# Routed-expert output buffers moved out of `m.xn` into spare `m.rows` and `m.silu` space, with one more layer-1 batch of shared-FFN work held until after the experts

A Trainium2 kernel in raw Bass, reviewed for correctness before it was run.

## The reference

~~~python
import numpy as np
import jax
import jax.numpy as jnp
def _softmax(x, axis=-1):
    return jax.nn.softmax(x, axis=axis)
def _gelu(x):
    return jax.nn.gelu(x, approximate=True)
def _silu(x):
    return jax.nn.silu(x)
def _sigmoid(x):
    return jax.nn.sigmoid(x)
def _layernorm(x, axis=-1, eps=1e-05):
    m = jnp.mean(x, axis=axis, keepdims=True)
    v = jnp.var(x, axis=axis, keepdims=True)
    return (x - m) / jnp.sqrt(v + eps)
def _scatter_add(tgt, idx, src, axis=0):
    return tgt.at[idx].add(src)
def _segment_sum(src, seg, n):
    return jax.ops.segment_sum(src, seg, n)
kernel_name = 'mk_macaron_d1_jaxref_r4_fb561a'
def setup_inputs(seed: int=0):
    np.random.seed(seed)
    _w = jnp.asarray
    def _L0_attn_setup():
        import jax, jax.numpy as jnp
        import numpy as np
        HEADS = 16
        key = jax.random.key(seed)
        k1, k2, k3 = jax.random.split(key, 3)
        B, N, C = (4, 1024, 256)
        x = jax.random.normal(k1, (B, N, C), dtype=jnp.float32)
        w_qkv = jax.random.normal(k2, (3 * C, C), dtype=jnp.float32) * C ** (-0.5)
        w_proj = jax.random.normal(k3, (C, C), dtype=jnp.float32) * C ** (-0.5)
        b_proj = jnp.zeros((C,), dtype=jnp.float32)
        return {'x': x, 'w_qkv': w_qkv, 'w_proj': w_proj, 'b_proj': b_proj}
    _L0_attn_in = _L0_attn_setup()
    def _L0_ffn_setup():
        import jax, jax.numpy as jnp
        import numpy as np
        DIM = 256
        E = 16
        TOPK = 2
        G = 4
        TOPK_G = 2
        INTER = 128
        N_SHARED = 2
        ROUTE_SCALE = 1.0
        def _gate(xf, gate_w, gate_b):
            scores = xf @ gate_w.T
            scores = jax.nn.softmax(scores.astype(jnp.float32), axis=-1)
            orig = scores
            scores = scores + gate_b
            T = xf.shape[0]
            sg = scores.reshape(T, G, E // G)
            group_scores = jax.lax.top_k(sg, 2)[0].sum(-1)
            _, gidx = jax.lax.top_k(group_scores, TOPK_G)
            keep = jax.nn.one_hot(gidx, G).sum(axis=1) > 0
            sg = jnp.where(keep[:, :, None], sg, -jnp.inf)
            scores = sg.reshape(T, E)
            _, idx = jax.lax.top_k(scores, TOPK)
            weights = jnp.take_along_axis(orig, idx, axis=1)
            weights = (weights * ROUTE_SCALE).astype(xf.dtype)
            return (weights, idx)
        key = jax.random.key(seed)
        ks = jax.random.split(key, 16)
        s = lambda fan_in: 1.0 / np.sqrt(fan_in)
        inp = {'x': jax.random.normal(ks[0], (4, 256, DIM), dtype=jnp.float32), 'gate_w': jax.random.normal(ks[1], (E, DIM), dtype=jnp.float32) * s(DIM), 'gate_b': jnp.zeros((E,), dtype=jnp.float32), 'We1': jax.random.normal(ks[2], (E, DIM, INTER), dtype=jnp.float32) * s(DIM), 'be1': jnp.zeros((E, INTER), dtype=jnp.float32), 'We2': jax.random.normal(ks[3], (E, INTER, DIM), dtype=jnp.float32) * s(INTER), 'be2': jnp.zeros((E, DIM), dtype=jnp.float32), 'We3': jax.random.normal(ks[4], (E, DIM, INTER), dtype=jnp.float32) * s(DIM), 'be3': jnp.zeros((E, INTER), dtype=jnp.float32), 'ws1': jax.random.normal(ks[5], (DIM, N_SHARED * INTER), dtype=jnp.float32) * s(DIM), 'bs1': jnp.zeros((N_SHARED * INTER,), dtype=jnp.float32), 'ws2': jax.random.normal(ks[6], (N_SHARED * INTER, DIM), dtype=jnp.float32) * s(N_SHARED * INTER), 'bs2': jnp.zeros((DIM,), dtype=jnp.float32), 'ws3': jax.random.normal(ks[7], (DIM, N_SHARED * INTER), dtype=jnp.float32) * s(DIM), 'bs3': jnp.zeros((N_SHARED * INTER,), dtype=jnp.float32)}
        return inp
    _L0_ffn_in = _L0_ffn_setup()
    _d = {'L0_attn_x': _L0_attn_in['x'], 'L0_attn_w_qkv': _L0_attn_in['w_qkv'], 'L0_attn_w_proj': _L0_attn_in['w_proj'], 'L0_attn_b_proj': _L0_attn_in['b_proj'], 'L0_ffn_gate_w': _L0_ffn_in['gate_w'], 'L0_ffn_gate_b': _L0_ffn_in['gate_b'], 'L0_ffn_We1': _L0_ffn_in['We1'], 'L0_ffn_be1': _L0_ffn_in['be1'], 'L0_ffn_We2': _L0_ffn_in['We2'], 'L0_ffn_be2': _L0_ffn_in['be2'], 'L0_ffn_We3': _L0_ffn_in['We3'], 'L0_ffn_be3': _L0_ffn_in['be3'], 'L0_ffn_ws1': _L0_ffn_in['ws1'], 'L0_ffn_bs1': _L0_ffn_in['bs1'], 'L0_ffn_ws2': _L0_ffn_in['ws2'], 'L0_ffn_bs2': _L0_ffn_in['bs2'], 'L0_ffn_ws3': _L0_ffn_in['ws3'], 'L0_ffn_bs3': _L0_ffn_in['bs3']}
    _x0 = _d['L0_attn_x']
    _d['L0_attn_x'] = jax.random.normal(jax.random.fold_in(jax.random.key(seed), 1), (8, 1024, 256), dtype=_x0.dtype)
    del _x0
    return _d
def reference(L0_attn_x, L0_attn_w_qkv, L0_attn_w_proj, L0_attn_b_proj, L0_ffn_gate_w, L0_ffn_gate_b, L0_ffn_We1, L0_ffn_be1, L0_ffn_We2, L0_ffn_be2, L0_ffn_We3, L0_ffn_be3, L0_ffn_ws1, L0_ffn_bs1, L0_ffn_ws2, L0_ffn_bs2, L0_ffn_ws3, L0_ffn_bs3):
    def _L0_attn_ref(x, w_qkv, w_proj, b_proj):
        import jax, jax.numpy as jnp
        import numpy as np
        HEADS = 16
        B, N, C = x.shape
        H = HEADS
        D = C // H
        qkv = x @ w_qkv.T
        q, k, v = jnp.split(qkv, 3, axis=-1)
        def to_bhdn(t):
            return t.reshape(B, N, H, D).transpose(0, 2, 3, 1)
        q = jax.nn.relu(to_bhdn(q))
        k = jax.nn.relu(to_bhdn(k))
        v = to_bhdn(v)
        eps = jnp.finfo(q.dtype).eps
        ksum = k.sum(axis=-1)
        z = 1.0 / (jnp.einsum('bhd,bhdn->bhn', ksum, q) + eps)
        context = jnp.einsum('bhdn,bhen->bhde', v, k)
        out = jnp.einsum('bhde,bhen->bhdn', context, q)
        out = out * z[:, :, None, :]
        out = out.transpose(0, 3, 1, 2).reshape(B, N, C)
        return out @ w_proj.T + b_proj
    def _L0_ffn_ref(x, gate_w, gate_b, We1, be1, We2, be2, We3, be3, ws1, bs1, ws2, bs2, ws3, bs3):
        import jax, jax.numpy as jnp
        import numpy as np
        DIM = 256
        E = 16
        TOPK = 2
        G = 4
        TOPK_G = 2
        INTER = 128
        N_SHARED = 2
        ROUTE_SCALE = 1.0
        def _gate(xf, gate_w, gate_b):
            scores = xf @ gate_w.T
            scores = jax.nn.softmax(scores.astype(jnp.float32), axis=-1)
            orig = scores
            scores = scores + gate_b
            T = xf.shape[0]
            sg = scores.reshape(T, G, E // G)
            group_scores = jax.lax.top_k(sg, 2)[0].sum(-1)
            _, gidx = jax.lax.top_k(group_scores, TOPK_G)
            keep = jax.nn.one_hot(gidx, G).sum(axis=1) > 0
            sg = jnp.where(keep[:, :, None], sg, -jnp.inf)
            scores = sg.reshape(T, E)
            _, idx = jax.lax.top_k(scores, TOPK)
            weights = jnp.take_along_axis(orig, idx, axis=1)
            weights = (weights * ROUTE_SCALE).astype(xf.dtype)
            return (weights, idx)
        shape = x.shape
        xf = x.reshape(-1, DIM)
        weights, idx = _gate(xf, gate_w, gate_b)
        combine = (jax.nn.one_hot(idx, E, dtype=xf.dtype) * weights[..., None]).sum(1)
        h1 = jnp.einsum('td,edi->tei', xf, We1) + be1
        h3 = jnp.einsum('td,edi->tei', xf, We3) + be3
        h = jax.nn.silu(h1) * h3
        yo = jnp.einsum('tei,eid->ted', h, We2) + be2
        y = jnp.einsum('te,ted->td', combine, yo)
        z = jax.nn.silu(xf @ ws1 + bs1) * (xf @ ws3 + bs3) @ ws2 + bs2
        return (y + z).reshape(shape)
    x = L0_attn_x
    x = x + 0.5 * _L0_ffn_ref(_layernorm(x, axis=-1), L0_ffn_gate_w, L0_ffn_gate_b, L0_ffn_We1, L0_ffn_be1, L0_ffn_We2, L0_ffn_be2, L0_ffn_We3, L0_ffn_be3, L0_ffn_ws1, L0_ffn_bs1, L0_ffn_ws2, L0_ffn_bs2, L0_ffn_ws3, L0_ffn_bs3)
    x = x + _L0_attn_ref(_layernorm(x, axis=-1), L0_attn_w_qkv, L0_attn_w_proj, L0_attn_b_proj)
    x = x + 0.5 * _L0_ffn_ref(_layernorm(x, axis=-1), L0_ffn_gate_w, L0_ffn_gate_b, L0_ffn_We1, L0_ffn_be1, L0_ffn_We2, L0_ffn_be2, L0_ffn_We3, L0_ffn_be3, L0_ffn_ws1, L0_ffn_bs1, L0_ffn_ws2, L0_ffn_bs2, L0_ffn_ws3, L0_ffn_bs3)
    return x
_drawn_inputs = setup_inputs
def setup_inputs(seed=0):
    import zlib
    import numpy as np
    out = dict(_drawn_inputs(seed))
    spreads = {'L0_attn_b_proj': (0.0, 0.1),
     'L0_ffn_gate_b': (0.0, 0.1),
     'L0_ffn_be1': (0.0, 0.556),
     'L0_ffn_be2': (0.0, 0.343),
     'L0_ffn_be3': (0.0, 0.547),
     'L0_ffn_bs1': (0.0, 0.1),
     'L0_ffn_bs2': (0.0, 0.1),
     'L0_ffn_bs3': (0.0, 0.1)}
    factors = {}
    for name, (base, spread) in spreads.items():
        noise = np.random.default_rng([zlib.crc32(name.encode()), seed]).standard_normal(out[name].shape)
        drawn = base * np.exp(spread * noise) if base else spread * noise
        out[name] = jnp.asarray(drawn.astype(out[name].dtype))
    for name, factor in factors.items():
        out[name] = (out[name] * factor).astype(out[name].dtype)
    return out
~~~

## The kernel before

This version passed the check below.

Parts that the change does not touch are left out, as marked.

~~~python
from contextlib import ExitStack
import numpy as np
import concourse.bass as bass
from concourse import mybir
FP32, BF16 = mybir.dt.float32, mybir.dt.bfloat16
I32, U32 = mybir.dt.int32, mybir.dt.uint32
ALU, ACT, AX = mybir.AluOpType, mybir.ActivationFunctionType, mybir.AxisListType
P = 128
BATCHES, SEQ, C = 8, 1024, 256
TOKENS = BATCHES * SEQ
NT = SEQ // P
KC = C // P
E, GROUPS, INTER = 16, 4, 128
STRIP = 32
STRIPS = P // STRIP
PER_GROUP = E // GROUPS
SHARED = 2 * INTER
HALF = SEQ // 2
HEADS, HD = 16, 16
CH = P // HD
LN_EPS = 1e-5
EPS = float(np.finfo(np.float32).eps)
ROW = C + 3
REGION = TOKENS + P
TILES = 2 * TOKENS // P + E - 1
SPARE = E * REGION
SPARE_TILES = TILES - 2 * TOKENS // P
XG_ROWS = SPARE + SPARE_TILES * P
TQ = P * 2
BE2, BS2 = 0, E * C
BPROJ = BS2 + C
NBIAS = BPROJ + C
SLOTS = 8
YSLOTS = 3
RB = 3
XS = 3
EARLY = 3
PIECES = 2
FSLOTS = 6
PIECE = NT * C // PIECES
LAYERS = 2
PAIRS = NT // 2
class Names:
    pass
def wait(eng, sem, count):
    if count > 0:
        eng.wait_ge(sem, count)
def apart(eng, passed):
    eng.sem_inc(passed, 1)
class Chain:
    def __init__(self, eng, sem):
        self.eng, self.sem, self.n = eng, sem, 0
    def did(self, ins):
        self.n += 1
        ins.then_inc(self.sem, 1)
    def settle(self):
        self.eng.wait_ge(self.sem, self.n)
    def then(self, ins):
        self.did(ins)
        self.settle()
def allocate(nc, ctx):
    m = Names()
    def sb(name, shape, dt=FP32):
        return ctx.enter_context(nc.sbuf_tensor(name, shape, dt))
# ... lines 65 to 67 left out
    m.b13 = sb("b13", [P, 2 * INTER])
    m.tile_b13 = sb("tile_b13", [P, 2, TILES])
    m.scores = m.tile_b13[:, :, :].rearrange("p n t -> p (n t)")[:, 0:2 * P]
    m.bias_rows = sb("bias_rows", [P, C], BF16)
    m.be2 = sb("be2", [P, E * C])
    m.gate_w = sb("gate_w", [P, KC, STRIP])
    m.gate_b = sb("gate_b", [P, E])
# ... lines 75 to 92 left out
    m.minus_half = sb("minus_half", [P, NT])
    m.pad = sb("pad", [P, ROW])
    m.rows = sb("rows", [P, 2 * NT * ROW])
    m.xnT = sb("xnT", [P, KC, SEQ])
    m.work = m.be2[:, 0:4 * HALF]
    m.stat = sb("stat", [P, NT, 6])
    m.mv = sb("mv", [P, NT, 2])
# ... lines 100 to 146 left out
    m.pad_to = sb("pad_to", [P, E], I32)
    m.rev_of = sb("rev_of", [P, TILES])
    m.is_expert = sb("is_expert", [P, TILES])
    m.rf = sb("rf", [P, SLOTS, 2])
    m.half_bs2 = sb("half_bs2", [P, C])
    m.rdest = sb("rdest", [P, SLOTS], U32)
    m.xn = sb("xn", [P, NT, C])
    m.att = sb("att", [P, NT * ROW + 2 * TQ])
    m.qT_sb = m.att[:, 0:4 * C].rearrange("p (k n) -> p k n", k=2)
    m.prod_q = m.att[:, 4 * C:6 * C]
# ... lines 157 to 162 left out
    m.bank = [ctx.enter_context(nc.psum_tensor(f"bank{i}", [P, 512], FP32)) for i in range(8)]
    m.xs = [part.rearrange("p (i r) -> p i r", i=NT)
            for part in (m.rows[:, 0:NT * ROW], m.rows[:, NT * ROW:2 * NT * ROW], m.att[:, 0:NT * ROW],
                         m.w13[:, 0:NT * ROW], m.w13[:, NT * ROW:2 * NT * ROW])]
    spare = 2 * NT * ROW + KC * SEQ
    small = m.w13[:, spare:spare + 11 * NT]
    m.own = Names()
    m.own.stat, m.own.mv, m.own.ve, m.own.rstd, m.own.nmr = m.stat, m.mv, m.ve, m.rstd, m.nmr
    m.early = Names()
    m.early.stat = small[:, 0:6 * NT].rearrange("p (i k) -> p i k", i=NT)
    m.early.mv = small[:, 6 * NT:8 * NT].rearrange("p (i k) -> p i k", i=NT)
    m.early.ve, m.early.rstd, m.early.nmr = (small[:, k * NT:(k + 1) * NT] for k in (8, 9, 10))
    m.xnTs = [part.rearrange("p (c n) -> p c n", c=KC)
              for part in (m.xn[:, :, :].rearrange("p i c -> p (i c)"), m.xnT[:, :, :].rearrange("p c n -> p (c n)"),
                           m.w_att[:, :], m.w2[:, 0:KC * SEQ], m.w2[:, KC * SEQ:2 * KC * SEQ],
                           m.w13[:, 2 * NT * ROW:2 * NT * ROW + KC * SEQ], m.w13[:, NT * ROW:NT * ROW + KC * SEQ],
                           m.w13[:, 0:KC * SEQ])]
    m.yf = [buf[:, n * 2 * PIECE:(n + 1) * 2 * PIECE].rearrange("p (k n) -> p k n", k=2)
            for buf, count in ((m.rows, 2), (m.w13, 4)) for n in range(count)]
    def part(at, n, width):
        return m.rows[:, at:at + n * width].rearrange("p (n w) -> p n w", n=n)
    m.rin = part(0, SLOTS, ROW)
    m.rT = part(SLOTS * ROW, RB, C)
    m.rgT = part(SLOTS * ROW + RB * C, RB, P)
    m.rw13 = m.att[:, 0:RB * KC * C].rearrange("p (n w) -> p n w", n=RB)
    m.rsilu = m.att[:, RB * KC * C:RB * (KC * C + P)].rearrange("p (n w) -> p n w", n=RB)
    m.ry = m.xn
    m.table = m.att[0:1, NT * ROW:NT * ROW + 2 * TQ].bitcast(I32)
    m.gT = m.work.rearrange("p (g m n) -> p g m n", g=2, m=2)
    m.silu = sb("silu", [P, 2, HALF])
    m.kq = m.work.rearrange("p (i n) -> p i n", i=NT)
    m.ylq = m.rows[:, 0:YSLOTS * 4 * C].rearrange("p (s k n) -> p s k n", s=YSLOTS, k=2)
    m.m_sb = m.rows[:, YSLOTS * 4 * C:YSLOTS * 4 * C + KC * C].rearrange("p (c n) -> p c n", c=KC)
    m.ksum_part = m.rows[:, YSLOTS * 4 * C + KC * C:YSLOTS * 4 * C + 2 * KC * C].rearrange("p (h n) -> p h n", h=2)
    return m
PARTS = 6 * BATCHES + 1
LEAD = (0, EARLY)
FIRST = ((0, 5, 9, 14, 18, 23, 27, 32, 37), (0, 5, 9, 14, 18, 23))
HELD = ((44, 46, 48), (35, *range(37, PARTS)))
TAIL = tuple(tuple(n for n in range(FIRST[L][-1], PARTS) if n not in HELD[L]) for L in range(LAYERS))
UPS, DOWNS = (4 * 7 + 2, 4 * 14), (PAIRS * 7 + 2, PAIRS * 14)
HELD_UP, HELD_DOWN = ((7, 2), (14, 0)), ((7, 1), (14, 0))
BIASED = (7, 6, 0, 1, 2, 3, 4, 5)
def held_ahead(n):
    return HELD[1][n + 3 if n else 0:n + 4]
def buffer_of(r):
    L, b = divmod(r, BATCHES)
    if L and b < EARLY:
        return XS + b % 2
    return (b - LEAD[L]) % XS
def rows_sent(r):
    return 16 * 2 * NT * sum(buffer_of(q) == buffer_of(r) for q in range(r + 1))
def user_of(r, place):
    return max([q for q in range(r) if place(q) == place(r)], default=None)
def slots_of(r):
    return r % BATCHES % XS
def xnT_of(r):
    L, b = divmod(r, BATCHES)
    return (3, 4, 5, 6, 7, 0, 1, 2)[b] if L else b % XS
def early(r):
    return BATCHES <= r < BATCHES + EARLY
def early_in(b, step):
    e, late = divmod(b - 1 - step, 2)
    return BATCHES + e if not late and 0 <= e < EARLY else None
def part_of(n):
    if n == 0:
        return 0, "up", 0
    b, k = divmod(n - 1, 6)
    return ((b, "up", 1), (b, "up", 2), (b, "down", 0), (b, "up", 3), (b + 1, "up", 0), (b, "down", 1))[k]
def slot_uses(L, n):
    return len(range(n, TILES * (L + 1), SLOTS))
def program(nc, m, d, sem):
    s = Names()
# ... lines 236 to 252 left out
    s.pads_ready, s.padded, s.table_ready = sem("pads_ready"), sem("padded"), sem("table_ready")
    s.bs2_in, s.be2_in, s.bias_added = sem("bs2_in"), sem("be2_in"), sem("bias_added")
    s.rows_ready, s.is_expert_ready = sem("rows_ready"), sem("is_expert_ready")
    s.tile_b13_ready, s.tile_b13_copied = sem("tile_b13_ready"), sem("tile_b13_copied")
    s.scattered = [sem(f"scattered{k}") for k in range(XS + 2)]
    s.rT_ready, s.rT_copied, s.rw13_copied = sem("rT_ready"), sem("rT_copied"), sem("rw13_copied")
    s.rh_ready, s.rsilu_ready, s.rgated_ready = sem("rh_ready"), sem("rsilu_ready"), sem("rgated_ready")
    s.ry_ready, s.ry_scaled, s.rmeta_ready = sem("ry_ready"), sem("ry_scaled"), sem("rmeta_ready")
    s.rows_in = [sem(f"rows_in{n}") for n in range(SLOTS)]
    s.rows_out = [sem(f"rows_out{n}") for n in range(SLOTS)]
    s.combined, s.a_stats_ready, s.a_rstd_ready = sem("combined"), sem("a_stats_ready"), sem("a_rstd_ready")
    s.a_nmr_ready, s.a_xn_half = sem("a_nmr_ready"), sem("a_xn_half")
# ... lines 265 to 307 left out
    with nc.Block() as block:
        @block.sync
        def _(sp):
# ... lines 311 to 313 left out
            def pads(L):
# ... lines 315 to 318 left out
                for start in starts:
                    sp.dma_start(d.xg[bass.ds(start, P), :], m.pad[:]).then_inc(s.padded, 16)
            def load_rows(L):
                sp.wait_ge(s.is_expert_ready, L + 1)
# ... lines 323 to 325 left out
                for i in range(TILES):
                    t = L * TILES + i
                    if i == SLOTS:
                        sp.wait_ge(s.y_ready, DOWNS[L])
                        sp.dma_start(m.be2[:, 0:E * C // 2], be2[0:E * C // 2].rearrange("(o c) -> o c", o=1)
                                     .to_broadcast([P, E * C // 2])).then_inc(s.be2_in, 16)
                    wait(sp, s.rT_ready, t + 1 - SLOTS)
                    wait(sp, s.rmeta_ready, t + 1 - SLOTS)
                    apart(sp, s.passed)
                    row = sp.value_load(m.table[0:1, TQ + i:TQ + i + 1], min_val=0, max_val=XG_ROWS - P)
                    sp.dma_start(m.rin[:, t % SLOTS, :], d.xg[bass.ds(row, P), :]).then_inc(s.rows_in[t % SLOTS], 16)
            def all_routed(L):
                for n in range(SLOTS):
                    sp.wait_ge(s.rows_out[n], 16 * slot_uses(L, n))
            be2 = d.biases[BE2:BE2 + E * C]
            yv = d.yt.rearrange("(k b p j) c -> b p k (j c)", k=2, b=BATCHES, p=P)
# ... lines 342 to 393 left out
        def _(pe):
            def transpose(r, n):
                g, c = divmod(n, KC)
                pe.wait_ge(s.xn_half, 2 * r + g + 1)
                wait(pe, s.xT_copied, 4 * r + n if r else n // 2 * 2)
                if n == 0:
                    wait(pe, s.rank_read, r - 1)
# ... lines 401 to 426 left out
            def up(r, u, between):
# ... lines 428 to 434 left out
                if (r, u) in HELD_UP:
                    pe.wait_ge(s.rgated_ready, TILES * (r // BATCHES + 1))
                    pe.wait_ge(s.ry_scaled, TILES * (r // BATCHES + 1))
                for k in range(2):
                    ws, bank, ready = ((m.ws1, h1_ps[mi], s.h1_ready), (m.ws3, h3_ps[mi], s.h3_ready))[k]
# ... lines 440 to 445 left out
            def down(r, g, between):
# ... lines 447 to 449 left out
                if (r, g) in HELD_DOWN:
                    pe.wait_ge(s.ry_scaled, TILES * (r // BATCHES + 1))
                for j in range(2):
                    wait(pe, s.y_added, PAIRS * r + 2 * g + j - 1)
# ... lines 454 to 469 left out
            def rank(r):
                ranks = ranks_of(r)
                pe.wait_ge(s.sel_ready, r + 1)
                if not early(r):
                    pe.wait_ge(s.xT_copied, 4 * (r + 1 if r % BATCHES == BATCHES - 1 else r + 2))
                nc.tensor.matmul(ranks, m.before[:], m.sel[:].rearrange("p i e -> p (i e)"), start=True, stop=False)
                for i in range(NT):
# ... lines 477 to 546 left out
            def experts(L):
                pe.wait_ge(s.tile_b13_copied, L + 1)
                if L:
                    pe.wait_ge(s.experts_in, 16 * (len(expert_loads) + 2))
                pe.wait_ge(s.gated_ready, UPS[L])
                pe.wait_ge(s.y_added, DOWNS[L])
                for i in range(-2, TILES + 2):
                    t = L * TILES + i
                    if routed(i + 2):
                        a = t + 2
                        pe.wait_ge(s.rows_in[a % SLOTS], 16 * (a // SLOTS) + 16)
                        wait(pe, s.rT_copied, a - 1)
                        for c in range(KC):
# ... lines 560 to 562 left out
                    if routed(i):
                        pe.wait_ge(s.rw13_copied, t + 1)
                        pe.wait_ge(s.rT_copied, t + 1)
                        wait(pe, s.rgated_ready, t + 1 - RB)
                        for n in range(2):
                            for c in range(KC):
# ... lines 569 to 573 left out
                    if routed(i - 2):
                        y = t - 2
                        e = expert_at(i - 2)
                        pe.wait_ge(s.rgated_ready, y + 1)
                        wait(pe, s.ry_scaled, y + 1 - RB)
                        nc.tensor.matmul(ry_ps[y % RB][:, 0:C], m.rgT[:, y % RB, :],
                                         m.w2[:, bass.ds(e, C)], start=True, stop=True).then_inc(s.ry_ready, 1)
            def a_transpose(b, n):
                g, c = divmod(n, KC)
                pe.wait_ge(s.a_xn_half, 2 * b + g + 1)
                wait(pe, s.a_xT_copied, 4 * b + n - (b == 0))
                if b == 0 and n == 0:
                    pe.wait_ge(s.rT_copied, TILES)
                if n == 0 and early_in(b - 1, 0) is not None:
                    pe.wait_ge(s.xT_copied, 4 * early_in(b - 1, 0) + 4)
# ... lines 589 to 592 left out
            def keys(b, i):
                pe.wait_ge(s.a_xT_copied, 4 * b + (2 if i < PAIRS else 4))
                wait(pe, s.k_copied, NT * b + i - 1)
                if b == 0 and i == 0:
# ... lines 597 to 691 left out
            for b in range(BATCHES):
# ... lines 693 to 718 left out
                for p in range(PAIRS):
# ... lines 720 to 722 left out
                    if more:
                        a_transpose(b + 1, p)
                    else:
                        transpose(BATCHES + EARLY, p)
                if more:
# ... lines 728 to 735 left out
            experts(1)
            for n in HELD[1]:
                shared(1, n)
        @block.scalar
        def _(act):
            def normalise(r, tiles=range(NT)):
                b, own, last_user = r % BATCHES, tiles_of(r), user_of(r, buffer_of)
                act.wait_ge(s.nmr_ready, r + 1)
                if last_user is not None:
                    act.wait_ge(s.scattered[buffer_of(r)], rows_sent(last_user))
                if r == BATCHES + EARLY:
                    act.wait_ge(s.combined, BATCHES * PAIRS)
                if r == BATCHES + EARLY + 1:
                    act.wait_ge(s.ay_ready, BATCHES * PAIRS)
                for i in tiles:
                    last = nc.scalar.activation(m.xs[buffer_of(r)][:, i, 0:C], m.xres[:, b, i, :], ACT.Identity,
                                                bias=own.nmr[:, i:i + 1], scale=own.rstd[:, i:i + 1])
                    if i % PAIRS == PAIRS - 1:
                        last.then_inc(s.xn_half, 1)
            def copy_xT(r, n):
                g, c = divmod(n, KC)
                act.wait_ge(s.xT_ready, 4 * r + n + 1)
                if XS <= r < BATCHES:
                    act.wait_ge(s.h3_ready, 4 * (r - XS) + 4)
                elif r == BATCHES + EARLY:
                    act.wait_ge(s.scattered[XS + 1], rows_sent(BATCHES + 1))
                elif r == BATCHES + EARLY + 1:
                    act.wait_ge(s.scattered[XS], rows_sent(BATCHES + 2))
                if r > BATCHES + EARLY:
                    act.wait_ge(s.ay_ready, BATCHES * PAIRS)
                nc.scalar.copy(m.xnTs[xnT_of(r)][:, c, g * HALF:(g + 1) * HALF], xT_of(r, n)[:]).then_inc(s.xT_copied, 1)
            def shared(L, n):
                b, kind, u = part_of(n)
                if b == BATCHES or kind == "down":
                    return
                mi = u % 2
                act.wait_ge(s.h1_ready, 4 * (L * BATCHES + b) + u + 1)
                nc.scalar.activation(m.silu[:, mi, :], h1_ps[mi][:], ACT.Silu,
                                     bias=m.bs1[:, mi:mi + 1]).then_inc(s.silu_ready, 1)
            def exponentials(r):
                act.wait_ge(s.shift_ready, r + 1)
                nc.scalar.activation(m.ex[:], m.sh[:], ACT.Exp).then_inc(s.exp_ready, 1)
            def meta(r):
                b = r % BATCHES
                xs = m.xs[buffer_of(r)]
                act.wait_ge(s.sel_ready, r + 1)
                nc.scalar.copy(xs[:, :, C:C + 1], m.tok[:, b, :].rearrange("p (i o) -> p i o", o=1))
                nc.scalar.copy(xs[:, :, C + 1:C + 3], m.rr[:].rearrange("p k i -> p i k")).then_inc(s.meta_written, 1)
            def route(L):
                for b in range(LEAD[L], BATCHES):
                    r = L * BATCHES + b
                    more = b + 1 < BATCHES
                    n, end = FIRST[L][b - LEAD[L]:b - LEAD[L] + 2]
                    if r == 0:
                        normalise(1, range(PAIRS))
                        exponentials(0)
                        shared(0, n)
                        normalise(1, range(PAIRS, NT))
                        shared(0, n + 1)
                        copy_xT(1, 0)
                        shared(0, n + 2)
                        for j in range(1, 4):
# ... lines 798 to 841 left out
            def experts(L):
                act.wait_ge(s.tile_b13_copied, L + 1)
                act.wait_ge(s.experts_in, 16 * (len(expert_loads) + 2 * L))
                for i in range(-2, TILES):
                    t = L * TILES + i
                    if routed(i + 2):
                        a = t + 2
                        act.wait_ge(s.rT_ready, a + 1)
                        wait(act, s.rh_ready, a + 1 - RB)
                        nc.scalar.copy(m.rT[:, a % RB, :], rT_ps[a % 2][:, 0:C]).then_inc(s.rT_copied, 1)
                        nc.scalar.copy(m.rw13[:, a % RB, :].rearrange("p (c n) -> p c n", c=KC),
                                       w13[:, :, bass.ds(expert_at(i + 2), C)]).then_inc(s.rw13_copied, 1)
                    if routed(i):
                        act.wait_ge(s.rh_ready, t + 1)
                        wait(act, s.rgated_ready, t + 1 - RB)
                        nc.scalar.activation(m.rsilu[:, t % RB, :], rh_ps[t % RB][:, 0:P], ACT.Silu,
                                             bias=m.tile_b13[:, 0, i:i + 1]).then_inc(s.rsilu_ready, 1)
# ... lines 859 to 904 left out
            for h in range(2):
                act.dma_start(x_tiles(0, h * PAIRS, PAIRS), x0_in[:, h * PIECE:(h + 1) * PIECE]
                              ).then_inc(s.x_first if h == 0 else s.x_in[0], 16)
            for dst, src in ffn_loads:
                act.dma_start(dst, src).then_inc(s.weights_in, 16)
# ... lines 910 to 976 left out
        def _(dve):
            TT, TR = nc.vector.tensor_tensor, nc.vector.tensor_reduce
# ... lines 979 to 1016 left out
            def slots(r):
# ... lines 1018 to 1030 left out
                if last_user is not None:
                    dve.wait_ge(s.scattered[buffer_of(last_user)], rows_sent(last_user))
                nc.vector.tensor_copy(m.slots[:, slots_of(r)], m.slot_f[:]).then_inc(s.slots_ready, 1)
                dve.wait_ge(s.rank_read, r + 1)
# ... lines 1035 to 1129 left out
            def table_work(L):
# ... lines 1131 to 1140 left out
                while step < E:
                    ch.did(nc.vector.tensor_copy(b_[:, 0:step], a[:, 0:step]))
                    ch.then(TT(b_[:, step:], a[:, step:], a[:, 0:E - step], ALU.add))
                    a, b_, step = b_, (m.inc_b if b_ is m.inc_a else m.inc_a), 2 * step
                    yield
                inc = a[:].rearrange("p (o e) -> p o e", o=1).to_broadcast([P, 2, E])
# ... lines 1147 to 1156 left out
                dve.wait_ge(s.table_ready, L + 1)
                yield
            def table_rows(L):
                dve.wait_ge(s.rows_ready, L + 1)
                nc.vector.tensor_copy(m.table, xT_ps[0:1, :])
                ch.then(nc.vector.tensor_scalar(m.rev_of[:], xT_ps[:, 0:TILES], -1.0 / C, float(E), ALU.mult, ALU.add))
                nc.vector.tensor_tensor(m.is_expert[:], m.rev_of[:], m.rev_part[:, 0:1].to_broadcast([P, TILES]),
                                        ALU.is_equal).then_inc(s.is_expert_ready, 1)
            def tile_biases(L):
                dve.wait_ge(s.tile_b13_ready, L + 1)
                nc.vector.tensor_copy(m.tile_b13[:].rearrange("p n t -> p (n t)"),
                                      logits_ps[:, 0:2 * TILES]).then_inc(s.tile_b13_copied, 1)
            def gated(r, u):
                g, mi = divmod(u, 2)
                dve.wait_ge(s.h3_ready, 4 * r + u + 1)
                dve.wait_ge(s.silu_ready, 4 * r + u + 1)
                wait(dve, s.y_ready, PAIRS * (r - 1) + 2 * g + 2)
                if r == BATCHES:
                    dve.wait_ge(s.qT_ready, BATCHES * PAIRS)
                nc.vector.scalar_tensor_tensor(m.gT[:, g, mi, :], h3_ps[mi][:], m.bs3[:, mi:mi + 1], m.silu[:, mi, :],
                                               ALU.add, ALU.mult).then_inc(s.gated_ready, 1)
            def add_shared(r, p):
                if r == BATCHES - 1 and p == 2:
                    dve.wait_ge(s.bias_added, 1)
                if r == 2 * BATCHES - 2 and p == 0:
                    dve.wait_ge(s.bias_added, BATCHES + 2)
                dve.wait_ge(s.y_ready, PAIRS * r + p + 1)
                x = x_tiles(r % BATCHES, 2 * p, 2)
                nc.vector.scalar_tensor_tensor(x, y_ps[p % 2][:], 0.5, x, ALU.mult, ALU.add).then_inc(s.y_added, 1)
            def shared(L, n, work, steps):
                b, kind, k = part_of(n)
                r = L * BATCHES + b
                if b == BATCHES or kind == "up":
                    for _ in range(steps):
                        next(work, None)
                    if b < BATCHES:
                        gated(r, k)
                    return
                for j in range(2):
                    add_shared(r, 2 * k + j)
                    for _ in range(steps * j // 2, steps * (j + 1) // 2):
                        next(work, None)
            def route(L):
                for b in range(LEAD[L], BATCHES):
                    r = L * BATCHES + b
                    work = route_work(r)
                    n, end = FIRST[L][b - LEAD[L]:b - LEAD[L] + 2]
                    if r == 0:
                        shared(0, n, work, 6)
                        shared(0, n + 1, work, 6)
# ... lines 1207 to 1224 left out
                    ahead = b + 2 < BATCHES
                    shared(L, n, work, (3 if b > LEAD[L] + 1 else 0) + 1 + ahead)
                    others = end - n - 1
                    for j in range(others):
# ... lines 1229 to 1240 left out
            def flags(i, t):
                n = t % SLOTS
                r, flag = m.rin[:, n, :], m.rf[:, n, :]
                dve.wait_ge(s.rows_in[n], 16 * (t // SLOTS) + 16)
                wait(dve, s.rows_out[n], 16 * (t // SLOTS))
                ch.did(TT(flag, r[:, C + 1:C + 3], m.rev_of[:, i:i + 1].to_broadcast([P, 2]), ALU.is_equal))
            def places(t):
                n = t % SLOTS
                r, flag = m.rin[:, n, :], m.rf[:, n, :]
                ch.settle()
                nc.vector.tensor_scalar(m.rdest[:, n:n + 1], flag[:, 1:2], float(TOKENS), r[:, C:C + 1], ALU.mult,
                                        ALU.add).then_inc(s.rmeta_ready, 1)
            def expert_at(i):
                _, (loaded,) = nc.values_load_multi_w_load_instructions(
                    m.table[0:1, i:i + 1], engines=(dve.engine,), min_val=0, max_val=(E - 1) * C,
                    skip_runtime_bounds_check_because="the table's making bounds them")
                return loaded
            def experts(L):
                for i in range(-1, TILES + 2):
                    t = L * TILES + i
                    if routed(i + 1):
                        flags(i + 1, t + 1)
                    if routed(i):
                        dve.wait_ge(s.rsilu_ready, t + 1)
                        wait(dve, s.ry_ready, t + 1 - RB)
                        nc.vector.scalar_tensor_tensor(
                            m.rgT[:, t % RB, :], rh_ps[t % RB][:, P:2 * P], m.tile_b13[:, 1, i:i + 1],
                            m.rsilu[:, t % RB, :], ALU.add, ALU.mult).then_inc(s.rgated_ready, 1)
                    if routed(i + 1):
                        places(t + 1)
                    if routed(i - 2):
                        y = t - 2
                        n = y % SLOTS
                        e = expert_at(i - 2)
                        if i == 2:
                            dve.wait_ge(s.be2_in, 16 * (L + 2))
                        dve.wait_ge(s.ry_ready, y + 1)
                        wait(dve, s.rows_out[n], 16 * (y // SLOTS))
                        TT(m.ry[:, n, :], ry_ps[y % RB][:, 0:C], m.be2[:, bass.ds(e, C)], ALU.add).then_inc(s.ry_scaled, 1)
            def combine(b, h):
                n = PAIRS * b + h
                y = m.ylq[:, n % YSLOTS]
                dve.wait_ge(s.bias_added, BIASED.index(b) + 1)
                x = x_tiles(b, 2 * h, 2)
                dve.wait_ge(s.weighted, n + 1)
                ch.then(TT(x, x, y[:, 0, :], ALU.add))
                TT(x, x, y[:, 1, :], ALU.add).then_inc(s.combined, 1)
                dve.wait_ge(s.combined, n + 1)
                stats(b, range(2 * h, 2 * h + 2))
            def a_negate_mean(b):
                dve.wait_ge(s.a_rstd_ready, b + 1)
                wait(dve, s.a_xn_half, 2 * b)
                nc.vector.scalar_tensor_tensor(m.nmr[:], m.mv[:, :, 0], -1.0, m.rstd[:], ALU.mult,
                                               ALU.mult).then_inc(s.a_nmr_ready, 1)
                dve.wait_ge(s.a_nmr_ready, b + 1)
            def sum_keys(b, h):
                dve.wait_ge(s.k_copied, NT * b + 4 * h + 4)
                wait(dve, s.ksum_spread, b)
                ch.then(TT(m.prod_q.rearrange("p (i n) -> p i n", i=2), m.kq[:, 4 * h:4 * h + 2, :],
                           m.kq[:, 4 * h + 2:4 * h + 4, :], ALU.add))
                TT(m.ksum_part[:, h, :], m.prod_q[:, 0:C], m.prod_q[:, C:2 * C], ALU.add).then_inc(s.ksum_ready, 1)
                dve.wait_ge(s.ksum_ready, 2 * b + h + 1)
            def mask(b):
# ... lines 1304 to 1443 left out
            for n in range(BATCHES * PIECES):
                b, h = divmod(n, PIECES)
                x, y = piece(n), m.yf[n % FSLOTS]
                for part in held_ahead(n):
                    shared(1, part, iter(()), 0)
                dve.wait_ge(s.bias_added, BATCHES + BIASED.index(b) + 1)
                dve.wait_ge(s.f_weighted, n + 1)
                TT(x, x, y[:, 0, :], ALU.add).then_inc(s.f_added, 1)
# ... lines 1452 to 1454 left out
        def _(pool):
# ... lines 1456 to 1468 left out
            def let_through(L, n, half):
                b, kind, k = part_of(n)
                r = L * BATCHES + b
                if kind == "up":
                    pool.wait_ge((s.h1_ready, s.h3_ready)[half], 4 * r + k + 1)
                else:
                    pool.wait_ge(s.y_ready, PAIRS * r + 2 * k + half + 1)
            def send(r, k, i):
                nc.gpsimd.indirect_dma_start(
                    out=d.xg, out_offset=bass.IndirectOffsetOnAxis(ap=m.slots[:, slots_of(r), k, i:i + 1], axis=0),
                    in_=m.xs[buffer_of(r)][:, i, :], in_offset=None).then_inc(s.scattered[buffer_of(r)], 16)
            def scatter(r, k):
                L, b = divmod(r, BATCHES)
                n = FIRST[L][b - LEAD[L]]
                for i in range(NT):
                    send(r, k, i)
                    if i == 3:
                        let_through(L, n + ((3, 6) if b == LEAD[L] else (1, 3))[k], k)
            def early_scatter(r, b):
                pool.wait_ge(s.meta_written, r + 1)
                pool.wait_ge(s.slots_ready, r + 1)
                for j in range(2 * NT):
                    if j < NT:
                        pool.wait_ge(s.k_ready, NT * b + j + 1)
                    elif j < NT + PAIRS:
                        pool.wait_ge(s.q_ready, PAIRS * b + j - NT + 1)
                    else:
                        pool.wait_ge(s.qT_ready, PAIRS * b + j - NT - PAIRS + 1)
                    apart(pool, s.passed)
                    send(r, j // NT, j % NT)
                    if b == BATCHES - 1 and j == 3:
                        rstd(BATCHES + EARLY)
                    if b == BATCHES - 1 and j == NT - 1:
                        rstd(BATCHES + EARLY + 1)
                    if b < BATCHES - 1 and j == NT - 1:
                        a_rstd(b + 1)
            def route(L):
# ... lines 1506 to 1512 left out
                    scatter(r, 0)
                    if r == BATCHES + EARLY:
                        rstd(r + 2)
                    elif b + 3 < BATCHES:
                        rstd(r + 3)
                    scatter(r, 1)
                    if r == BATCHES + EARLY:
                        rstd(r + 3)
            def add_bias(L, j):
                b, j = BIASED[j // (2 * NT)], j % (2 * NT)
                c = j % 2 * P
                x = m.xres[:, b, j // 2, c:c + P]
                last = nc.gpsimd.tensor_tensor(x, x, m.half_bs2[:, c:c + P], ALU.add)
                if j == 2 * NT - 1:
                    last.then_inc(s.bias_added, 1)
            def experts(L):
                for i in range(TILES):
                    t = L * TILES + i
                    n = t % SLOTS
                    pool.wait_ge(s.ry_scaled, t + 1)
                    pool.wait_ge(s.rmeta_ready, t + 1)
                    apart(pool, s.passed)
                    nc.gpsimd.indirect_dma_start(
                        out=d.yt, out_offset=bass.IndirectOffsetOnAxis(ap=m.rdest[:, n:n + 1], axis=0),
                        in_=m.ry[:, n, :], in_offset=None,
                        bounds_check=last_row, oob_is_err=False).then_inc(s.rows_out[n], 16)
                    if i == 0:
                        pool.wait_ge(s.y_added, DOWNS[L])
                    if i % 3 < 2:
                        add_bias(L, 2 * (i // 3) + i % 3)
                    else:
                        pool.wait_ge(s.rh_ready, min(t + 4, TILES * (L + 1)))
            ch.did(nc.gpsimd.memset(m.minus_half[:], -0.5))
            ch.did(nc.gpsimd.memset(m.ident[:], 0.0))
            ch.did(nc.gpsimd.memset(m.ones3[:], 0.0))
            ch.did(nc.gpsimd.memset(m.before[:], 0.0))
            ch.did(nc.gpsimd.memset(m.earlier[:], 0.0))
            ch.did(nc.gpsimd.memset(m.head_mask[:], 1.0))
            ch.did(nc.gpsimd.memset(m.ones_f[:], 1.0))
            ch.did(nc.gpsimd.memset(m.pad[:], 0.0))
            ch.did(nc.gpsimd.memset(m.gate_w[:, :, E:], 0.0))
            ch.did(nc.gpsimd.iota(m.rev[:], [[-1, E]], base=E, channel_multiplier=0, **small))
            ch.did(nc.gpsimd.iota(m.region0[:], [[REGION, E]], base=0, channel_multiplier=0, **small))
            ch.did(nc.gpsimd.iota(m.rev_part[:], [[1, 1]], base=E, channel_multiplier=-1, **small))
            ch.did(nc.gpsimd.iota(m.tile_no[:], [[P, 2]], base=0, channel_multiplier=1, **small))
            ch.did(nc.gpsimd.iota(m.tok[:], [[SEQ, BATCHES], [1, NT]], base=0, channel_multiplier=NT, **small))
            ch.settle()
            ch.did(nc.gpsimd.affine_select(out=m.ident[:], in_=m.ident[:], compare_op=ALU.not_equal, fill=1.0,
                                           base=0, pattern=[[-1, P]], channel_multiplier=1))
# ... lines 1562 to 1587 left out
            experts(0)
            left = iter(range(2 * (TILES // 3) + min(TILES % 3, 2), 2 * NT * BATCHES))
            for _ in range(6):
                add_bias(0, next(left))
# ... lines 1592 to 1594 left out
            for b in range(BATCHES):
                sent = early_in(b, 2)
                if sent is not None:
                    early_scatter(sent, b)
                else:
                    a_rstd(b + 1)
                if early_in(b + 1, 0) is not None:
                    rstd(early_in(b + 1, 0))
            route(1)
            experts(1)
            for j in range(2 * (TILES // 3) + min(TILES % 3, 2), 2 * NT * BATCHES):
                add_bias(1, j)
            for n in range(SLOTS):
                pool.wait_ge(s.rows_out[n], 16 * slot_uses(LAYERS - 1, n))
def build(nc, drams):
    d = Names()
# ... lines 1611 to 1625 left out
    d.xg = nc.dram_tensor("expert_rows", (XG_ROWS, ROW), FP32, kind="Internal").ap()
    d.yt = nc.dram_tensor("routed_rows", (2 * TOKENS, C), FP32, kind="Internal").ap()
    d.bias_parts = nc.dram_tensor("bias_parts", (3, NBIAS), BF16, kind="Internal").ap()
    with ExitStack() as ctx:
        m = allocate(nc, ctx)
        def sem(name):
            return ctx.enter_context(nc.semaphore(name))
        program(nc, m, d, sem)
def kernel(**inputs):
# ... lines 1635 to 1660 left out
    for name, v in laid.items():
        v = np.ascontiguousarray(v)
        arrays[f"in_{name}"] = v
        drams[name] = nc.dram_tensor(f"in_{name}", v.shape, mybir.dt.from_np(v.dtype), kind="ExternalInput").ap()
    drams["out"] = nc.dram_tensor("out_0", (BATCHES, SEQ, C), FP32, kind="ExternalOutput").ap()
# ... lines 1666 to 1669 left out
~~~

## The change

The change frees `m.xn` during the expert phase so that it can keep batch 13's transposed activations. That batch's shared FFN can then run after the layer-1 experts, beside the final combine. The routed outputs rotate through seven buffers instead of eight: three in the unused end of `m.rows` and four in `m.silu`, which is idle while the experts run. Held parts, phase counts, bias order and buffer-reuse waits are shifted to match.

~~~diff
--- before.py
+++ after.py
@@ -31,8 +31,9 @@
 BPROJ = BS2 + C
 NBIAS = BPROJ + C
 SLOTS = 8
 YSLOTS = 3
+RYSLOTS = 7
 RB = 3
 XS = 3
 EARLY = 3
 PIECES = 2
@@ -185,27 +186,29 @@
     m.rT = part(SLOTS * ROW, RB, C)
     m.rgT = part(SLOTS * ROW + RB * C, RB, P)
     m.rw13 = m.att[:, 0:RB * KC * C].rearrange("p (n w) -> p n w", n=RB)
     m.rsilu = m.att[:, RB * KC * C:RB * (KC * C + P)].rearrange("p (n w) -> p n w", n=RB)
-    m.ry = m.xn
     m.table = m.att[0:1, NT * ROW:NT * ROW + 2 * TQ].bitcast(I32)
     m.gT = m.work.rearrange("p (g m n) -> p g m n", g=2, m=2)
     m.silu = sb("silu", [P, 2, HALF])
+    rest = SLOTS * ROW + RB * C + RB * P
+    m.ry = [m.rows[:, rest + n * C:rest + (n + 1) * C] for n in range(3)] + [
+        m.silu[:, n // 2, n % 2 * C:(n % 2 + 1) * C] for n in range(4)]
     m.kq = m.work.rearrange("p (i n) -> p i n", i=NT)
     m.ylq = m.rows[:, 0:YSLOTS * 4 * C].rearrange("p (s k n) -> p s k n", s=YSLOTS, k=2)
     m.m_sb = m.rows[:, YSLOTS * 4 * C:YSLOTS * 4 * C + KC * C].rearrange("p (c n) -> p c n", c=KC)
     m.ksum_part = m.rows[:, YSLOTS * 4 * C + KC * C:YSLOTS * 4 * C + 2 * KC * C].rearrange("p (h n) -> p h n", h=2)
     return m
 PARTS = 6 * BATCHES + 1
 LEAD = (0, EARLY)
 FIRST = ((0, 5, 9, 14, 18, 23, 27, 32, 37), (0, 5, 9, 14, 18, 23))
-HELD = ((44, 46, 48), (35, *range(37, PARTS)))
+HELD = ((44, 46, 48), (29, *range(31, PARTS)))
 TAIL = tuple(tuple(n for n in range(FIRST[L][-1], PARTS) if n not in HELD[L]) for L in range(LAYERS))
-UPS, DOWNS = (4 * 7 + 2, 4 * 14), (PAIRS * 7 + 2, PAIRS * 14)
-HELD_UP, HELD_DOWN = ((7, 2), (14, 0)), ((7, 1), (14, 0))
-BIASED = (7, 6, 0, 1, 2, 3, 4, 5)
+UPS, DOWNS = (4 * 7 + 2, 4 * 13), (PAIRS * 7 + 2, PAIRS * 13)
+HELD_UP, HELD_DOWN = ((7, 2), (13, 0)), ((7, 1), (13, 0))
+BIASED = (7, 6, 5, 0, 1, 2, 3, 4)
 def held_ahead(n):
-    return HELD[1][n + 3 if n else 0:n + 4]
+    return HELD[1][n + 4 if n else 0:n + 5]
 def buffer_of(r):
     L, b = divmod(r, BATCHES)
     if L and b < EARLY:
         return XS + b % 2
@@ -769,8 +772,11 @@
                 if b == BATCHES or kind == "down":
                     return
                 mi = u % 2
                 act.wait_ge(s.h1_ready, 4 * (L * BATCHES + b) + u + 1)
+                if (L * BATCHES + b, u) in HELD_UP:
+                    for t in range(TILES * (L + 1) - RYSLOTS, TILES * (L + 1) - 3):
+                        act.wait_ge(s.rows_out[t % SLOTS], 16 * (t // SLOTS) + 16)
                 nc.scalar.activation(m.silu[:, mi, :], h1_ps[mi][:], ACT.Silu,
                                      bias=m.bs1[:, mi:mi + 1]).then_inc(s.silu_ready, 1)
             def exponentials(r):
                 act.wait_ge(s.shift_ready, r + 1)
@@ -1177,10 +1183,10 @@
                                                ALU.add, ALU.mult).then_inc(s.gated_ready, 1)
             def add_shared(r, p):
                 if r == BATCHES - 1 and p == 2:
                     dve.wait_ge(s.bias_added, 1)
-                if r == 2 * BATCHES - 2 and p == 0:
-                    dve.wait_ge(s.bias_added, BATCHES + 2)
+                if r == 2 * BATCHES - 3 and p == 0:
+                    dve.wait_ge(s.bias_added, BATCHES + 3)
                 dve.wait_ge(s.y_ready, PAIRS * r + p + 1)
                 x = x_tiles(r % BATCHES, 2 * p, 2)
                 nc.vector.scalar_tensor_tensor(x, y_ps[p % 2][:], 0.5, x, ALU.mult, ALU.add).then_inc(s.y_added, 1)
             def shared(L, n, work, steps):
@@ -1269,15 +1275,16 @@
                     if routed(i + 1):
                         places(t + 1)
                     if routed(i - 2):
                         y = t - 2
-                        n = y % SLOTS
                         e = expert_at(i - 2)
                         if i == 2:
                             dve.wait_ge(s.be2_in, 16 * (L + 2))
                         dve.wait_ge(s.ry_ready, y + 1)
-                        wait(dve, s.rows_out[n], 16 * (y // SLOTS))
-                        TT(m.ry[:, n, :], ry_ps[y % RB][:, 0:C], m.be2[:, bass.ds(e, C)], ALU.add).then_inc(s.ry_scaled, 1)
+                        last_user = y - RYSLOTS
+                        if last_user >= 0:
+                            dve.wait_ge(s.rows_out[last_user % SLOTS], 16 * (last_user // SLOTS) + 16)
+                        TT(m.ry[y % RYSLOTS], ry_ps[y % RB][:, 0:C], m.be2[:, bass.ds(e, C)], ALU.add).then_inc(s.ry_scaled, 1)
             def combine(b, h):
                 n = PAIRS * b + h
                 y = m.ylq[:, n % YSLOTS]
                 dve.wait_ge(s.bias_added, BIASED.index(b) + 1)
@@ -1533,9 +1540,9 @@
                     pool.wait_ge(s.rmeta_ready, t + 1)
                     apart(pool, s.passed)
                     nc.gpsimd.indirect_dma_start(
                         out=d.yt, out_offset=bass.IndirectOffsetOnAxis(ap=m.rdest[:, n:n + 1], axis=0),
-                        in_=m.ry[:, n, :], in_offset=None,
+                        in_=m.ry[t % RYSLOTS], in_offset=None,
                         bounds_check=last_row, oob_is_err=False).then_inc(s.rows_out[n], 16)
                     if i == 0:
                         pool.wait_ge(s.y_added, DOWNS[L])
                     if i % 3 < 2:
~~~

## The check

The check is the build for the chip, then a run in the instruction-level simulator with its race detector on. The run must end, and the outputs must be finite and agree with the reference within bounds. The ways it can end:

A. it passes
B. a data race: two accesses to the same memory (SBUF, PSUM or DRAM) that nothing orders, a PSUM bank conflict among them
C. a semaphore race: a wait that different increments can meet, or an increment or clear that is not ordered with a wait and can change what the wait sees
D. deadlock or hang: instructions wait on each other for ever, whether the build finds the cycle, the simulator stops, or the run times out
E. NaN or inf turns up in an output or on the way
F. wrong values: finite, but they differ from the reference by more than the check allows
G. a read of memory that was never written or still holds another tile's data, or an access out of bounds
H. the build refuses the kernel: no space, an operand or instruction that the hardware rules do not allow, or a check of the builder such as low-precision accumulation
I. the chip stops the program with an error

## The review, before the run

**Shapes and space.** `rest` = 2072 + 768 + 384 = 3224. Three buffers of 256 end at 3992, inside the 4144 columns of `m.rows`. The other four fill `m.silu` `[P, 2, 512]` exactly. `rw13` and `rsilu` end at 1920 in `m.att`, below the table at 2072. Safe.

**Held lists.** Part 29 is (5, up, 0), part 30 is (4, down, 1), and parts 31 to 48 are the rest of batches 5 to 7. `UPS[1]` = `DOWNS[1]` = 52 therefore matches everything before r=13. `HELD[1]` has 19 entries. `held_ahead` takes five at n=0 and one per trip afterwards, ending with part 48 at n=14. Batch 7's second half is added at n=15, after it. Safe.

**Bias order.** `BIASED` starts 7, 6, 5, and `add_shared` at r=13, p=0 waits for `BATCHES + 3`. Each `experts` call does 2·47 + 2 = 96 bias pieces, which is six batches. The waits of `combine(0)` to `combine(2)` (4, 5, 6) are met by then. No cycle seen.

**Entry to the expert phase.** The first DVE writes to `m.silu` (y=3..6) wait on `ry_ready`. PE increments it only after `pe.wait_ge(s.gated_ready, UPS[L])`, so `gated` has finished reading. The `m.rows` part follows the row loads and transposes, as `rT` and `rgT` already did. The later reuses of `m.rows` by `ylq` and `yf` read `d.yt`, so they should follow `all_routed`; those load lines are not shown.

**Rotation inside the phase.** DVE waits on `rows_out[last_user % SLOTS]` for 16·(last_user // 8) + 16, with `last_user = y - RYSLOTS`. The eight semaphores still go by t % 8. `flags` holds each to one transfer in flight, so no wait can be met by a mixture of increments. Safe.

**Exit from the phase: the place that deserves least trust.** ACT overwrites `m.silu` in the held up parts while indirect DMAs may still be reading it as `m.ry[3..6]`. The new guard is `for t in range(TILES * (L + 1) - RYSLOTS, TILES * (L + 1) - 3)`. It assumes the last seven tiles put their first four in `m.silu` and their last three in `m.rows`. The buffer, however, is chosen by the global index `t % RYSLOTS`.

- `TILES` = 128 + 15 = 143. In layer 0 the guard covers t=136..139, and 136 % 7 = 3, so these are buffers 3, 4, 5, 6. Correct.
- In layer 1 the end is 286, and 286 % 7 = 6. The guard covers t=279..282, which are buffers 6, 0, 1, 2. Three of those are in `m.rows`.
- The last users of buffers 3, 4 and 5 are t=283, 284 and 285. Their semaphores, `rows_out[3]`, `[4]` and `[5]`, are not waited for.

Held part (13, up, 0) writes `m.silu[:, 0, :]`, which is buffers 3 and 4. The next part writes `m.silu[:, 1, :]`, which includes buffer 5.

A possible other cover is `act.wait_ge(s.h1_ready, ...)`. It reaches back through PE's `pe.wait_ge(s.ry_scaled, TILES * (r // BATCHES + 1))`. That proves DVE wrote all 286 results, not that the DMAs finished reading them: Pool issues each transfer only after `ry_scaled`. Waiting for t=282 proves nothing about later transfers. The Trainium skill's "DMA: Bandwidth & Descriptors" page gives a transfer's full completion count as what orders a dependent access. Pool's final `rows_out` waits and SP's `all_routed` do not feed PE or ACT before this write.

An earlier wait in ACT's omitted tail, such as weighing a `yf` piece first, could still cover it. DVE runs the held parts before waiting on `f_weighted`, and the guard itself suggests ACT does the same.

If nothing covers it, ACT's write and the DMA's read of `m.silu` are unordered, which the race detector should report before any value is compared.

Chances: A 0.09, B 0.83, C 0.01, D 0.03, E 0.00, F 0.02, G 0.01, H 0.01, I 0.00.

Forecast: B

## The result

The version failed with a data race.

~~~text
RaceCondition: Single-core race (core 0)
WRITE(silu) without proper synchronization with prior op READ(silu) that updates rows_out3 to 576, but this WRITE only waited on rows_out3 >= 560. The prior op is SDMA packets on SWDGE queue 0 (qPoolDynamic) engines 0,1,2,3,4,5,6,7,8,9,10,11,12,13,14,15 (#539 on engine 0).
Prior Instruction I-30683 :  PL DMACopy out=[dt.float32@routed_rows_set:[[256, 16384], [1, 256]]] in=[dt.float32@silu_set:[[1024, 128], [1, 256]], dt.uint32@rdest_set+3:[[8, 128], [1, 1]], R[Pool_val_16383_28185]] queue=qPoolDynamic mode=Copy oob_is_err=False cce_op=AluOpType.bypass single_packet=False ant_dge_precooked=False  update:S[rows_out3]+=16
Current Instruction I-19669 : ACT Activation wait:S[rows_out2]>=576 out=[dt.float32@silu_set:[[1024, 128], [1, 512]]] in=[dt.float32@bank4_set:[[512, 128], [1, 512]], dt.float32@bs1_set:[[2, 128], [1, 1]], 1, 0] func=ActivationFunctionType.Silu  update:S[silu_ready]++1
~~~

## The repair

A later version passed the same check. Against the failing version:

~~~diff
--- before.py
+++ after.py
@@ -1274,22 +1274,22 @@
                             m.rsilu[:, t % RB, :], ALU.add, ALU.mult).then_inc(s.rgated_ready, 1)
                     if routed(i + 1):
                         places(t + 1)
                     if routed(i - 2):
                         y = t - 2
                         e = expert_at(i - 2)
                         if i == 2:
                             dve.wait_ge(s.be2_in, 16 * (L + 2))
                         dve.wait_ge(s.ry_ready, y + 1)
-                        last_user = y - RYSLOTS
-                        if last_user >= 0:
+                        if i - 2 >= RYSLOTS:
+                            last_user = y - RYSLOTS
                             dve.wait_ge(s.rows_out[last_user % SLOTS], 16 * (last_user // SLOTS) + 16)
-                        TT(m.ry[y % RYSLOTS], ry_ps[y % RB][:, 0:C], m.be2[:, bass.ds(e, C)], ALU.add).then_inc(s.ry_scaled, 1)
+                        TT(m.ry[(i - 2) % RYSLOTS], ry_ps[y % RB][:, 0:C], m.be2[:, bass.ds(e, C)], ALU.add).then_inc(s.ry_scaled, 1)
             def combine(b, h):
                 n = PAIRS * b + h
                 y = m.ylq[:, n % YSLOTS]
                 dve.wait_ge(s.bias_added, BIASED.index(b) + 1)
                 x = x_tiles(b, 2 * h, 2)
                 dve.wait_ge(s.weighted, n + 1)
                 ch.then(TT(x, x, y[:, 0, :], ALU.add))
                 TT(x, x, y[:, 1, :], ALU.add).then_inc(s.combined, 1)
                 dve.wait_ge(s.combined, n + 1)
@@ -1535,19 +1535,19 @@
             def experts(L):
                 for i in range(TILES):
                     t = L * TILES + i
                     n = t % SLOTS
                     pool.wait_ge(s.ry_scaled, t + 1)
                     pool.wait_ge(s.rmeta_ready, t + 1)
                     apart(pool, s.passed)
                     nc.gpsimd.indirect_dma_start(
                         out=d.yt, out_offset=bass.IndirectOffsetOnAxis(ap=m.rdest[:, n:n + 1], axis=0),
-                        in_=m.ry[t % RYSLOTS], in_offset=None,
+                        in_=m.ry[i % RYSLOTS], in_offset=None,
                         bounds_check=last_row, oob_is_err=False).then_inc(s.rows_out[n], 16)
                     if i == 0:
                         pool.wait_ge(s.y_added, DOWNS[L])
                     if i % 3 < 2:
                         add_bias(L, 2 * (i // 3) + i % 3)
                     else:
                         pool.wait_ge(s.rh_ready, min(t + 4, TILES * (L + 1)))
             ch.did(nc.gpsimd.memset(m.minus_half[:], -0.5))
             ch.did(nc.gpsimd.memset(m.ident[:], 0.0))
~~~

## Which parts matter

Each of these was run through the same check:

- only the part of the repair at lines 1283 to 1286 (from `last_user = y - RYSLOTS`) of the failing version: failed with a data race, as before
- only the part of the repair at lines 1544 to 1544 (from `in_=m.ry[t % RYSLOTS], in_offset=None,`) of the failing version: failed with a data race ("RaceCondition: Single-core race (core 0) / WRITE(rows) without proper synchronization with prior op READ(rows) that updates rows_out7 to 288, but this WRITE only waited on rows_out7 >= 272. The prior op is SDMA packets on SWDGE queue 0 (qPoolDynamic) engines 0,1,2,3,4,5,6,7,8,9,10,11,12,13,14,15 (#399 on engine 0). / Prior Instruction I-29982 :  PL DMACopy out=[dt.float32@routed_rows_set:[[256, 16384], [1, 256]]] in=[dt.float32@rows_set+3224:[[4144, 128], [1, 256]], dt.uint32@rdest_set+7:[[8, 128], [1, 1]], R[Pool_val_16383_28185]] queue=qPoolDynamic mod")

## Why

**The fault.** The buffer index and the guard count tiles differently. DVE fills `m.ry[y % RYSLOTS]` and Pool sends `m.ry[t % RYSLOTS]`, where y and t run on through both layers. The ACT guard `for t in range(TILES * (L + 1) - RYSLOTS, TILES * (L + 1) - 3)` takes the first four of a layer's last seven tiles and relies on those four being the last users of `m.silu`. That needs each layer to begin at buffer 0.

`TILES` is 2·8192/128 + 15 = 143, and 143 % 7 = 3. Layer 0 begins at buffer 0 and layer 1 at buffer 3. Buffers 0 to 2 lie in `m.rows`, and 3 to 6 in `m.silu`.

- Layer 0: the guard covers t = 136 to 139, which are buffers 3, 4, 5, 6. This is right.
- Layer 1: the guard covers t = 279 to 282, which are buffers 6, 0, 1, 2. The last users of buffers 3, 4 and 5 are t = 283, 284 and 285, and none of them is awaited.

**The message.** `rows_out3` reaching 576 means t % 8 = 3 and 16·(t // 8) + 16 = 576, so t = 283. It uses buffer 283 % 7 = 3, and the printed read of 256 columns at the start of `silu_set` is that buffer. The ACT instruction carries `rows_out2>=576`, which is t = 282, the guard's last wait. It writes 512 columns from the start, so it is held part (13, up, 0).

The weaker bound of 560 belongs to t = 275. DVE had waited for it, both in `flags` for tile 283 and as `last_user` for tile 282, and that reached ACT through `ry_scaled`, PE and `h1_ready`. The same chain proves that DVE wrote all 286 results. It does not prove that the DMAs have read them, since Pool issues each transfer only after `ry_scaled`.

By the same arithmetic t = 284 and 285 are also unguarded. The printed report names only t = 283.

**The repair.** It leaves the guard alone and restarts the index in each layer. DVE writes `m.ry[(i - 2) % RYSLOTS]` and Pool reads `m.ry[i % RYSLOTS]`. A layer's last seven tiles, i = 136 to 142, then use buffers 3, 4, 5, 6, 0, 1, 2, so in layer 1 the four awaited tiles really are the last users of `m.silu`. This is a cure: the wait now covers the full completion of those reads.

**Both index changes are needed together.**

- DVE part alone: it still raced, as before. Pool still takes t = 283 from buffer 3, so that read remains unguarded; in layer 1 it also takes buffer (i + 3) % 7 while DVE fills i % 7. The row prints no message.
- Pool part alone: the race moved to `rows`. `rows_out7` at 288 is t = 143, the first tile of layer 1, read from buffer 0 at `rows_set+3224`. DVE still goes by y % 7 and next writes buffer 0 for y = 147, having waited for tile 140. That is the likely writer, but the quoted message stops before naming it.

The new test `if i - 2 >= RYSLOTS:` drops the waits on layer 0's tiles for the first seven tiles of layer 1. The passing run reports no race without them. It was not run apart from the DVE index, and nothing suggests that it cures anything.

A smaller repair keeps the global index and has the guard await those of the last seven tiles with `t % RYSLOTS >= 3` (not run). In layer 1 these are t = 279, 283, 284 and 285.

The changes to `HELD`, `UPS`, `DOWNS`, `BIASED` and the `bias_added` wait stand unaltered in the passing version. Holding batch 13 makes (13, up, 0) the exposed part, but the mistake is not in those lines.

## On a chip

It can do harm: ACT may overwrite a routed result while the DMA is still reading it, and, where that tile holds routed rows and not only spare ones, SiLU values would then be sent to `d.yt` in their place, with no error. The Trainium skill's page "DMA: Bandwidth & Descriptors" gives the full completion count of the transfer itself as the ordering that is needed, and ACT does not wait for it before this write; whether the timing would collide on a given run is not shown.

## The review in hindsight

The forecast was right, and so was the cause. The deciding step was "In layer 1 the end is 286, and 286 % 7 = 6": the review put real numbers into the guard for both layers instead of accepting it after layer 0. It named t=283 with `rows_out[3]` and held part (13, up, 0), which is the pair the tool reported. It also closed the tempting cover by `ry_scaled`, seeing that this proves the write into the buffer and not the DMA's read out of it.

There is one slip. "The first DVE writes to `m.silu` (y=3..6)" holds for layer 0 only; in layer 1 the first tile, y=143, already goes to buffer 3. The conclusion stands, because PE waits for `gated_ready` at `UPS[L]` before any `ry_ready` of that layer.

## What to carry to other kernels

When a ring of buffers is resized, check every place that infers a slot from a position in the loop, and do it for each pass. A running index modulo the ring size starts each pass at slot 0 only if the tile count is a multiple of the ring size. Change the writer's and the reader's index together: here either alone still raced. Before memory that a DMA reads is used again, wait for a completion count that proves the read finished, such as that transfer's own full completion count; a semaphore saying that its data was produced does not order the read.
